# A change to a kernel

A Trainium2 kernel in Tile. Each change is traced through the code before it is run; then its result is given, and at the end why.

## The kernel

This version passes the check below. Parts that the changes do not touch are left out, as marked.

~~~python
import math
from contextlib import ExitStack
import concourse.bass as bass
import concourse.tile as tile
from concourse import mybir
from concourse.masks import make_identity
from concourse._compat import with_exitstack
F32 = mybir.dt.float32
BF16 = mybir.dt.bfloat16
F16 = mybir.dt.float16
F8 = mybir.dt.float8e4
I32 = mybir.dt.int32
# ... lines 13 to 15 left out
PSUM = bass.MemoryType.PSUM
DRAM = bass.MemoryType.DRAM
P = 128
# ... lines 19 to 21 left out
BLOCKS = (52, 100, 220, 180, 130, 100)
# ... lines 23 to 30 left out
def _edges_below(n, E, N):
    f = math.sqrt(min(n, N) / N)
    return E * f, Z_SIGMA * math.sqrt(E * f * (1.0 - f))
def _edges_between(lo, hi, E, N):
    p = math.sqrt(min(hi, N) / N) - math.sqrt(lo / N)
    return E * p + Z_SIGMA * math.sqrt(E * p * (1.0 - p))
# ... lines 37 to 64 left out
):
# ... lines 66 to 73 left out
    NP = NT * P
    T = (E + P - 1) // P
# ... lines 76 to 79 left out
    assert NT % LG == 0 and FO == FI and 2 * FO == FH and E % 16 == 0 and sum(BLOCKS) == T
# ... lines 81 to 92 left out
    for tb in BLOCKS:
        offs.append(offs[-1] + tb * P)
    NB = len(BLOCKS)
# ... lines 96 to 111 left out
    k_of = [math.ceil(_edges_between(lo, hi, E, N) / P) for lo, hi in zip(first_of, first_of[1:])]
# ... lines 113 to 126 left out
    dram = ctx.enter_context(tc.tile_pool(name="fdram", bufs=1, space=DRAM))
    tab_h = dram.tile([NP, 3 * FI + 4], BF16, name="tab_h")
    tab_t = dram.tile([NT, P, FH], F32, name="tab_t")
    tab_r = dram.tile([NP, 3 * FH], BF16, name="tab_r")
    tab_s = dram.tile([NP, 3 * FO], BF16, name="tab_s")
    tab_a = dram.tile([H4, P, NT, P // 2], BF16, name="tab_a")
    xq = dram.tile([NP, FO], F32, name="xq")
    assert all(tb % 2 == 0 for tb in BLOCKS)
    kept = [tb // 2 + 1 for tb in BLOCKS]
# ... lines 136 to 144 left out
    with tc.tile_pool(name="pads", bufs=1) as pp:
# ... lines 146 to 159 left out
        for b, n in enumerate(kept):
# ... lines 161 to 188 left out
    at = 0
    for g0, g1 in g_of:
        m_at.append(at)
        at += g1 - g0 + 1
# ... lines 193 to 199 left out
    def bank(pool, tag, name, shape=None, bufs=None):
        t = pool.tile([P, FH], F32, tag=one_tag.get(id(pool), tag), name=name, **({"bufs": bufs} if bufs else {}))
        if shape is None:
            return t
        n = math.prod(shape)
# ... lines 205 to 207 left out
    def product(wp, pst, psm, w, rhs, put):
        k_n = w.shape[1] // P
        for m in range(w.shape[0] // P):
# ... lines 211 to 217 left out
            pm = bank(psm, "pm", "pm_w", (rhs.shape[2],))
# ... lines 219 to 223 left out
    def bias_rows(psm, b, rhs, put, *more):
        pm = bank(psm, "pm", "pm_b", (rhs.shape[2],))
# ... lines 226 to 244 left out
    def parts(v, F, put):
        hi, mid, lo = (put[:, i * F : (i + 1) * F] for i in range(3))
        nc.scalar.copy(hi, v)
        nc.vector.tensor_sub(v, v, hi)
        nc.scalar.copy(mid, v)
        nc.vector.tensor_sub(lo, v, mid)
    def merged(*lists):
        keyed = [((i + 1.0) / len(l), n, i, f) for n, l in enumerate(lists)
                 for i, f in enumerate(l)]
        return [f for _, _, _, f in sorted(keyed, key=lambda v: v[:3])]
    def build(d, A, keys, pool, psb, shared=None):
        sk, mk, r0 = keys
        work = []
        for w in range(d * WT, (d + 1) * WT):
            hold = {}
            for k in range(k_of[w]):
                r = row_of[w, k] - r0
                hots = {}
                def hot(r=r, hots=hots, i=len(work)):
                    hots[0] = pool.tile([P, P], BF16, name="hs", bufs=LOOK + 3)
                    if shared is not None and i >= shared and i % 2:
                        nc.vector.tensor_scalar(hots[0], iota_b, sk[:, r : r + 1], 0.0,
                                                op0=ALU.add, op1=ALU.is_equal)
                    else:
                        t = pool.tile([P, P], BF16, name="ht", bufs=3)
                        nc.scalar.activation(t, iota_b, AF.Abs, bias=sk[:, r : r + 1])
                        nc.scalar.activation(hots[0], t, AF.Relu, bias=one, scale=-1.0)
                    hots[1] = pool.tile([P, NT * WIN], BF16, name="hm", bufs=LOOK + 3)
                    nc.vector.tensor_scalar(hots[1], iota_w, mk[:, r : r + 1], None,
                                            op0=ALU.is_equal)
                def run(k=k, w=w, hots=hots, hold=hold):
                    if k == 0:
                        hold[0] = bank(psb, "pb", "pb", (NT * WIN,))
                    nc.tensor.matmul(hold[0], hots[0], hots[1], start=(k == 0),
                                     stop=(k == k_of[w] - 1))
                    if k == k_of[w] - 1:
                        c = (w % WT) * WIN
                        nc.vector.tensor_reduce(most[:, w : w + 1], hold[0], AX.X, ALU.max)
                        nc.scalar.copy(A[:, :, c : c + WIN],
                                       hold[0].rearrange("p (s c) -> p s c", c=WIN),
                                       saturate=True)
                        if w % WT == WT - 1:
                            nc.sync.dma_start(tab_a[d], A.bitcast(BF16))
                work.append((hot, run))
        return work
    def build_narrow(d, keys, pool, psb, copies):
        sk, mk, r0 = keys
        work = []
        held = {}
        for v in range(WT2):
            r = row_of[NW1 + (d - H1) * WT2 + v, 0] - r0
            def hot(r=r, v=v):
                i = v % 4
                if i == 0:
                    held["ht"] = pool.tile([P, 4, P], BF16, name="ht", bufs=2)
                nc.scalar.activation(held["ht"][:, i, :], iota_b, AF.Abs, bias=sk[:, r : r + 1])
                hm = pool.tile([P, NT * WIN2], BF16, name="hm", bufs=16)
                nc.vector.tensor_scalar(hm, iota_w[:, : NT * WIN2], mk[:, r : r + 1], None,
                                        op0=ALU.is_equal)
                held["hm", v] = hm
                if i == 3:
                    hs = pool.tile([P, 4, P], BF16, name="hs", bufs=5)
                    nc.scalar.activation(hs, held["ht"], AF.Relu, bias=one, scale=-1.0)
                    held["hs", v // 4] = hs
            def run(v=v):
                if v == 0:
                    held["A"] = pool.tile([P, NT, P], F8, name="A", bufs=2)
                A = held["A"]
                i = v % 2
                if i == 0:
                    held["pb"] = bank(psb, "pb", "pb", (2 * NT, WIN2))
                pb = held["pb"]
                nc.tensor.matmul(pb[:, i * NT : (i + 1) * NT, :].rearrange("p s c -> p (s c)"),
                                 held["hs", v // 4][:, v % 4, :], held.pop(("hm", v)),
                                 start=True, stop=True)
                def copy(pb=pb):
                    c = (v - 1) * WIN2
                    nc.scalar.copy(
# ... lines 323 to 329 stand in the diff
                    many = pool.tile([P, 13, P], BF16, name="many", bufs=1)
                    nc.scalar.activation(many[:, : s1 - s0, :], A[:, s0:s1, :], AF.Relu,
                                         bias=less, accum_out=most[:, at : at + 1])
                if i == 1:
                    for f in copies[:2]:
                        f()
                    del copies[:2]
                    copies.insert(0, copy)
                    if v == WT2 - 1:
                        copies.extend(lambda n=n: look(n) for n in range(len(LOOKS)))
            work.append((hot, run))
        return work
    LOOK = 4
    class Hub:
        def __init__(self, work=(), look=LOOK):
            self.look = look
            self.work, self.hot_at = [], []
            self.done = 0
            self.hot = 0
            self.passed = 0
            self.add(work)
        def add(self, work):
            for w in work:
                if isinstance(w, tuple) and w[0]:
                    self.hot_at.append(len(self.work))
                elif not isinstance(w, tuple):
                    w = (None, w)
                self.work.append(w)
        def left(self):
            return len(self.work) - self.done
        def rest(self):
            at = set(self.hot_at[: self.hot])
            return [(None if i in at else w[0], w[1])
                    for i, w in enumerate(self.work) if i >= self.done]
        def advance(self, to):
            while self.done < min(to, len(self.work)):
                if self.work[self.done][0]:
                    self.passed += 1
                while self.hot < min(self.passed + self.look, len(self.hot_at)):
                    self.work[self.hot_at[self.hot]][0]()
                    self.hot += 1
                self.work[self.done][1]()
                self.done += 1
    def sums(pool, psg, table, F, srcT, keyT, jb, h, done, deep, hub, wait=0, counts=0, todo=None, rest=0,
             wide=False, aside=()):
        W = 3 * F + (counts and counts + 1)
        ring = pool.tile([P, deep, W], BF16, name="ring", bufs=1)
        acc = {}
        ahead = 6
        hot = {}
        pair = []
        before = hub.done
        j0 = g_of[h][0] * G
        def one_hot(j):
            hot[j] = pool.tile([P, P], BF16, name="hot", bufs=ahead + 4)
            nc.vector.tensor_scalar(hot[j], iota_b, keyT[:, j - jb : j - jb + 1], None,
                                    op0=ALU.is_equal)
        def gather(j):
            nc.gpsimd.indirect_dma_start(
                out=ring[:, j % deep, :], out_offset=None, in_=table,
                in_offset=bass.IndirectOffsetOnAxis(ap=srcT[:, j - jb : j - jb + 1], axis=0),
            )
        for j in range(j0, j0 + ahead):
            one_hot(j)
        for g in range(g_of[h][0], NG):
            pg = bank(psg, "pg", "pg", (2 * F if wide else F + counts,))
            n = min(G, T - g * G)
            for k in range(n):
                j = g * G + k
                X = ring[:, j % deep, :]
                gather(j)
                if j + ahead < T:
                    one_hot(j + ahead)
                if wide:
                    nc.tensor.matmul(pg, hot[j], X[:, : 2 * F], start=(k == 0), stop=False)
                    nc.tensor.matmul(pg[:, :F], hot[j], X[:, 2 * F :], start=False,
                                     stop=(k == n - 1))
# ... lines 407 to 413 left out
                at = j - j0 + 1
                if at > wait:
                    hub.advance(before + math.ceil((len(hub.work) - before) * (at - wait)
                                                   / (T - j0 - wait - rest)))
                while len(pair) < 2 and todo:
                    pair.append([todo.pop(0), 0])
                for i, t in enumerate(list(pair)):
# ... lines 421 to 423 left out
                    if next(t[0], None) is None:
                        pair.remove(t)
                if aside and next(aside[0], None) is None:
                    aside.pop(0)
            for d in range(h, NT):
# ... lines 429 to 439 left out
                if g == g1:
                    todo.append(done(d, acc.pop(d)))
        while aside:
            for _ in aside.pop(0):
                pass
        for t in [t for t, _ in pair] + list(todo):
            for _ in t:
                pass
        del todo[:]
    def dense(ss, block, rows, F, psd, done, extra=0, wide=False, own=None):
        hold = {}
        def run(s):
# ... lines 452 to 467 left out
            if s == ss[-1]:
                done(hold[0])
# ... lines 470 to 482 left out
    def kept_row(b, t, whole, half):
# ... lines 484 to 486 left out
        nc.vector.tensor_scalar(t, t, -(BLOCKS[b] / 2.0 - 1.0), None, op0=ALU.add)
        nc.vector.tensor_tensor(t, t, half, op=ALU.max)
    def segments():
# ... lines 490 to 492 left out
        for b, tb in enumerate(BLOCKS):
            t0 = offs[b] // P
            for flat, put in ((sflat, srcI), (dflat, dstI)):
                nc.sync.dma_start(
                    put[:, t0 : t0 + tb],
                    flat[offs[b] : offs[b + 1]].rearrange("(p t) -> p t", t=tb),
                )
        for _ in range(60):
# ... lines 501 to 504 left out
        for b, tb in enumerate(BLOCKS):
            t0 = offs[b] // P
            sl_ = slice(t0, t0 + tb)
            nc.vector.memset(same[:, t0 : t0 + 1], 0.0)
            nc.vector.tensor_copy(rows_df[:, b : b + 1], dstF[:, t0 : t0 + 1])
            nc.vector.tensor_copy(rows_dl[:, b : b + 1], dstF[:, t0 + tb - 1 : t0 + tb])
# ... lines 511 to 538 left out
    As = [bpool.tile([P, NT, P], F8, name="A0", bufs=1)]
    part0 = sum(k_of[:WT]) * PART0 // 100
    made = Hub(build(0, As[0], (sk1, mk1, 0), bpool, psb1, part0))
    with ExitStack() as pro:
        pst = pro.enter_context(tc.tile_pool(name="pst0", bufs=3, space=PSUM))
        psm = pro.enter_context(tc.tile_pool(name="psm0", bufs=3, space=PSUM))
# ... lines 545 to 607 left out
        sel = [ep.tile([P, n], F32, name=f"sel{c}")
               for c, n in enumerate((RB1, *(NC - 1) * (RB * P - RB1,)))]
# ... lines 610 to 626 left out
        pc = bank(psm, "pm", "pc_c", (NC,))
# ... lines 628 to 655 left out
        def row_begins(b0, b1, cs):
            pa = bank(psm, "pm", "pa", (RB, 2))
# ... lines 658 to 665 left out
        def check_room():
            pr_ = bank(psm, "pm", "pr_s", (NC * P,))
# ... lines 668 to 687 left out
        def window_rows(b):
            mk = mk1 if b < RB1 // P else mkR
            got = []
            for flat in (dflat, sflat):
# ... lines 692 to 696 left out
                got.append(t)
            f = ep.tile([P, 2, P], F32, name="wrowf", bufs=2)
            nc.vector.tensor_scalar(f[:, 0, :], got[0], atF[:, b, 1:2], None, op0=ALU.subtract)
            nc.vector.tensor_copy(f[:, 1, :], got[1])
# ... lines 701 to 734 left out
        def tail_keys():
# ... lines 736 to 740 left out
            pb = bank(psm, "pm", "pb_f", (nw,))
# ... lines 742 to 786 left out
        def products1():
            yield from product(ep, pst, psm, W1_self, w2p, Wa)
            yield from product(ep, pst, psm, W1_neigh, w2p, Wb)
            yield from bias_rows(psm, b1c, w2p, crow, b2p)
# ... lines 791 to 805 left out
        for g in range(len(groups)):
# ... lines 807 to 809 left out
            next(steps, None)
# ... lines 811 to 814 left out
        for _ in steps:
            pass
# ... lines 817 to 820 left out
        made.advance(part0)
# ... lines 822 to 827 left out
    with ExitStack() as on:
        pst = on.enter_context(tc.tile_pool(name="pst1", bufs=1, space=PSUM))
        psm = on.enter_context(tc.tile_pool(name="psm1", bufs=1, space=PSUM))
        psg = on.enter_context(tc.tile_pool(name="psg1", bufs=2, space=PSUM))
        psd = on.enter_context(tc.tile_pool(name="psd1", bufs=2, space=PSUM))
        wk = on.enter_context(tc.tile_pool(name="fl1", bufs=2))
        def h0_row(s):
            return Z1[:, s, :]
        def done1(d, acc):
            r = rmean[:, d : d + 1]
            nc.vector.tensor_copy(deg[:, d : d + 1], acc[:, FI : FI + 1])
            nc.vector.tensor_scalar_max(r, acc[:, FI : FI + 1], 1.0)
            nc.vector.reciprocal(r, r)
            o = only[:, d : d + 1]
            nc.vector.tensor_scalar(o, acc[:, FI + 1 : FI + 2], float(P), None, op0=ALU.mult)
            nc.vector.tensor_add(o, o, acc[:, FI + 2 : FI + 3])
            m1 = wk.tile([P, FI], F32, name="m1")
            nc.scalar.activation(m1, acc[:, :FI], AF.Copy, scale=r)
            yield 1
            yield 1
            yield 1
            pt = bank(pst, "pt", "pt_m", (2 * KI, P))
            for k in range(KI):
                for part in range(3):
                    c = part * FI + k * P
                    nc.tensor.matmul(pt[:, k, :], Z1[:, d, c : c + P], ident_b,
                                     start=(part == 0), stop=(part == 2))
            for k in range(KI):
                nc.tensor.transpose(pt[:, KI + k, :], m1[:, k * P : (k + 1) * P], ident)
            th = wk.tile([P, 2 * KI, P], F32, name="th")
            nc.scalar.copy(th, pt)
            nc.sync.dma_start(tab_t[d].rearrange("p (k n) -> p k n", n=P), th)
            yield 1
            yield 1
            yield 1
            yield 1
            ph = bank(psm, "pm", "pm_hp")
            for k in range(KI):
                nc.tensor.matmul(ph, th[:, k, :], Wa[:, k, :], start=(k == 0), stop=False)
            yield 1
            for k in range(KI):
                nc.tensor.matmul(ph, th[:, KI + k, :], Wb[:, k, :], start=False,
                                 stop=(k == KI - 1))
            hp = wk.tile([P, FH], F32, name="hpf")
            nc.vector.tensor_add(hp, ph, crow)
            nc.scalar.activation(hp, hp, AF.Relu)
            nc.sync.dma_start(tab_p[d * P : (d + 1) * P, :], hp)
        todo = []
        As.append(wk.tile([P, NT, P], F8, name="A1", bufs=1))
        builds = [None] + [build(d, As[d % 2], (sk1, mk1, 0), bpool, psb1) for d in range(1, H1)]
        denses = [dense(range(NT), lambda s, A=As[d % 2]: A[:, s, :], h0_row, FI, psd,
                        lambda acc, d=d: todo.append(done1(d, acc)), extra=3)
                  for d in range(H1)]
        work = []
        for d in range(H1):
            work += merged(denses[d], builds[d + 1]) if d + 1 < H1 else denses[d]
        hub = Hub(made.rest() + work)
        sums(wk, psg, tab_h, FI, srcT, keyT, JC * P, H1, done1, 14, hub, counts=3, todo=todo, rest=24,
             aside=[segments()])
    layer1.close()
    def node_rows(pool, psm):
        def t(w=NT, dt=F32):
            return pool.tile([P, w], dt, name="nr%d" % next(names))
        names = iter(range(99))
        inc, exc, end, beg = t(), t(), t(), t()
        nc.vector.tensor_tensor_scan(inc, deg, deg, 0.0, op0=ALU.add, op1=ALU.max)
        nc.vector.tensor_sub(exc, inc, deg)
        diff = t(P)
        nc.gpsimd.iota(diff, pattern=[[1, P]], base=0, channel_multiplier=-1,
                       allow_small_or_imprecise_dtypes=True)
        nc.vector.tensor_scalar(diff, diff, 0.0, None, op0=ALU.is_gt)
        ones = t(P)
        nc.vector.memset(ones, 1.0)
        ps = bank(psm, "pm", "ps_n", (NT,))
        nc.tensor.matmul(ps, ones, exc, start=True, stop=False)
        nc.tensor.matmul(ps, diff, deg, start=False, stop=True)
        nc.vector.tensor_copy(beg, ps)
        nc.vector.tensor_add(end, beg, deg)
        d1, has = t(), t()
        nc.vector.tensor_scalar(d1, deg, 1.0, None, op0=ALU.add)
        nc.vector.reciprocal(rgcn, d1)
        nc.vector.tensor_scalar(has, deg, 0.0, None, op0=ALU.is_gt)
        yield
# ... lines 911 to 917 stand in the diff
            nc.vector.scalar_tensor_tensor(ok, q, 0.0, has, op0=ALU.is_ge, op1=ALU.mult)
            nc.vector.scalar_tensor_tensor(ok, beg, float(offs[b + 1]), ok, op0=ALU.is_lt,
                                           op1=ALU.mult)
            nc.vector.tensor_mul(q, q, ok)
            yield
            nc.vector.tensor_scalar(pI, q, 1.0 / tb, None, op0=ALU.mult)
            nc.vector.tensor_copy(pF, pI)
            nc.vector.scalar_tensor_tensor(t_, pF, -float(tb), q, op0=ALU.mult, op1=ALU.add)
            nc.vector.tensor_scalar(off, t_, 0.0, None, op0=ALU.is_lt)
            nc.vector.tensor_sub(pF, pF, off)
            nc.vector.scalar_tensor_tensor(t_, off, float(tb), t_, op0=ALU.mult, op1=ALU.add)
            yield
            nc.vector.tensor_scalar(off, t_, float(tb), None, op0=ALU.is_ge)
            nc.vector.tensor_add(pF, pF, off)
            nc.vector.scalar_tensor_tensor(t_, off, -float(tb), t_, op0=ALU.mult, op1=ALU.add)
            yield
            kept_row(b, t_, pI, off)
            nc.vector.scalar_tensor_tensor(t_, t_, float(P), pF, op0=ALU.mult, op1=ALU.add)
            yield
            nc.vector.scalar_tensor_tensor(off, pF, float(tb), beg, op0=ALU.mult,
                                           op1=ALU.subtract)
            nc.vector.tensor_scalar(off, off, -float(offs[b]), None, op0=ALU.is_ge)
            nc.vector.tensor_scalar(pF, pF, float(kept[b] * P + 1), None, op0=ALU.add)
            nc.vector.tensor_sub(pF, pF, t_)
            nc.vector.tensor_mul(pF, pF, off)
            nc.vector.tensor_add(t_, t_, pF)
            yield
            nc.vector.tensor_scalar(t_, t_, float(run_at[b]), None, op0=ALU.add)
            nc.vector.tensor_sub(off, only, t_)
            nc.vector.tensor_mul(off, off, lone)
            nc.vector.tensor_add(t_, t_, off)
            nc.vector.tensor_scalar(t_, t_, -z, None, op0=ALU.add)
            nc.vector.tensor_mul(t_, t_, ok)
            nc.vector.tensor_scalar(rows_of[b], t_, z, None, op0=ALU.add)
            yield
        for k in range(4):
            over = t()[:1, :]
            nc.vector.memset(over, 0.0)
            if k % 2:
                nc.vector.tensor_tensor(over[:, H1 : NT - 1], lim[:, k, H1 : NT - 1],
                                        beg[:1, H1 + 1 :], op=ALU.is_lt)
            else:
                nc.vector.tensor_tensor(over[:, H1:], lim[:, k, H1:], beg[:1, H1:], op=ALU.is_gt)
            nc.vector.tensor_reduce(bad[:1, 4 + k : 5 + k], over, AX.X, ALU.max)
    span3 = ctx.enter_context(tc.tile_pool(name="span3", bufs=1))
    jb = g_of[H3][0] * G
    srcE = span3.tile([P, T - jb], I32, name="srcE")
    nc.scalar.dma_start(srcE, stash_e[0, :, jb - JC * P : T - JC * P].bitcast(I32))
    keyE = span3.tile([P, T - jb], F32, name="keyE")
    nc.scalar.dma_start(keyE, stash_e[1, :, jb - JC * P : T - JC * P])
    acc3 = [span3.tile([P, FH], F32, name=f"acc3_{d}") for d in range(H3)]
    begun = set()
    def add3(d, v):
        if d in begun:
            nc.vector.tensor_add(acc3[d], acc3[d], v)
        else:
            begun.add(d)
            nc.scalar.copy(acc3[d], v)
    with tc.tile_pool(name="fl2c", bufs=1) as ck, ExitStack() as late:
        pst = psm = late.enter_context(tc.tile_pool(name="pst2", bufs=3, space=PSUM))
        one_tag[id(pst)] = "pw"
        psd = late.enter_context(tc.tile_pool(name="psd2", bufs=2, space=PSUM))
        psb = late.enter_context(tc.tile_pool(name="psb2", bufs=2, space=PSUM))
        psr = late.enter_context(tc.tile_pool(name="psr2", bufs=1, space=PSUM))
        usA = ck.tile([P, KI, FH], F32, name="usA")
        usB = ck.tile([P, KI, FH], F32, name="usB")
        un = ck.tile([P, KH, FH], F32, name="unf")
        skR = ck.tile([P, RB * P - RB1], F32, name="skR")
        mkR = ck.tile([P, RB * P - RB1], F32, name="mkR")
        nc.scalar.dma_start(skR, stash_k[:, 0, RB1:])
        nc.scalar.dma_start(mkR, stash_k[:, 1, RB1:])
        keepT = ck.tile([P, NB, P], F32, name="keepTf")
        contT = ck.tile([P, NB, P], F32, name="contTf")
        xmore = late.enter_context(tc.tile_pool(name="xrows2", bufs=3))
        def chains():
            for b in range(NB):
                rows = bank(pst, "pt", "rowsf", (2, P))
                for i, v in enumerate((rows_df, rows_dl)):
                    nc.tensor.transpose(rows[:, i, :], v[:, b : b + 1].to_broadcast([P, P]),
                                        ident)
                yield
                rl = wk.tile([P, P], F32, name="rl")
                nc.vector.tensor_copy(rl, rows[:, 1, :])
                nc.vector.tensor_tensor(keepT[:, b, 1:], rl[:, 1:], rl[:, : P - 1],
                                        op=ALU.is_equal)
                nc.vector.tensor_tensor(contT[:, b, 1:], rows[:, 0, 1:], rl[:, : P - 1],
                                        op=ALU.is_equal)
                for v in (keepT, contT):
                    nc.vector.memset(v[:, b, 0:1], 0.0)
                yield
        def products2(wp):
            wfc = load_w(wp, W_fc, KH, FO, "wfcf")
            b1c, b2c, b3c, b4c = (load_col(wp, b, f"col{i}")
                                  for i, b in enumerate((b1, b2, b3, b4)))
# ... lines 1012 to 1018 left out
            def prod(w, rhs, put):
                return product(wp, pst, psm, w, rhs, put)
# ... lines 1021 to 1027 left out
            yield from bias_rows(psm, b1c, us, b1r)
            yield from bias_rows(psm, b2c, V, b2r, b1r)
            yield from bias_rows(psm, b4c, wfc, b4r, bfc)
            yield from bias_rows(psm, b3c, B4, qrow, b2r)
            nc.vector.tensor_add(qrow[:, :FO], qrow[:, :FO], b4r)
        wk = late.enter_context(tc.tile_pool(name="fl2", bufs=2))
        top = late.enter_context(ExitStack())
        wpool = top.enter_context(tc.tile_pool(name="fw2", bufs=1))
        def carry(b, last):
# ... lines 1037 to 1048 left out
                    op0=ALU.mult, op1=ALU.max,
                )
                nc.vector.tensor_mul(cT[:, k, :], seg[:, :P], contT[:, b, :])
                yield
            fix = wk.tile([P, FH], F32, name="fixf", bufs=1)
            nc.gpsimd.indirect_dma_start(
                out=fix, out_offset=None, in_=rows2[0 : run_at[b] + n_of[b] - P, :],
                in_offset=bass.IndirectOffsetOnAxis(ap=fixI[:, b : b + 1], axis=0),
            )
            for _ in range(4):
                yield
            pc = bank(psm, "pm", "pcf")
            for k in range(KH):
                nc.tensor.transpose(pc[:, k * P : (k + 1) * P], cT[:, k, :], ident)
            for _ in range(3):
                yield
            nc.vector.tensor_tensor(fix, fix, pc, op=ALU.max)
            nc.sync.dma_start(runs[b][n_of[b] - P :, :], fix)
            for _ in range(4):
                yield
        def totals(d):
            tots = []
            for b in range(b_of[d][0], b_of[d][1] + 1):
                t = wk.tile([P, FH], F32, name="tot", bufs=4)
                nc.gpsimd.indirect_dma_start(
                    out=t, out_offset=None, in_=rows2[0 : run_at[b] + n_of[b], :],
                    in_offset=bass.IndirectOffsetOnAxis(ap=rows_of[b][:, d : d + 1], axis=0),
                )
                tots.append(t)
            th = wk.tile([P, 2 * KI, P], F32, name="th2", bufs=4)
            nc.scalar.dma_start(th, tab_t[d].rearrange("p (k n) -> p k n", n=P))
            return tots, th
        def own2(pm, th, w, k0):
            for k in range(KI):
                nc.tensor.matmul(pm, th[:, k0 + k, :], w[:, k, :], start=(k0 + k == 0), stop=False)
        def done2(d, tail=False):
            tots, th = totals(d)
            if tail:
                pm = bank(psm, "pm", "pm_prf")
                own2(pm, th, usA, 0)
                own2(pm, th, usB, KI)
            for _ in range(6 if len(tots) == 1 else 10):
                yield
            hm = tots[0]
            for t in tots[1:]:
                tc.keep_in_program_order(nc.vector.tensor_tensor(hm, hm, t, op=ALU.max))
            yield
            pt = bank(pst, "pt", "pt_hTf", (KH, P))
            for j in range(KH):
                turned = nc.tensor.transpose(pt[:, j, :], hm[:, j * P : (j + 1) * P], ident)
                if j == 0:
                    tc.keep_in_program_order(turned)
            yield
            hT = wk.tile([P, KH, P], F32, name="hTf")
            nc.scalar.copy(hT, pt)
            yield
            if not tail:
                pm = bank(psm, "pm", "pm_prf")
                own2(pm, th, usA, 0)
                yield
                own2(pm, th, usB, KI)
                yield
            for c in range(KH):
                nc.tensor.matmul(pm, hT[:, c, :], un[:, c, :], start=False, stop=(c == KH - 1))
                if c == 1:
                    yield
            yield
            yield
            yield
            r3 = early_pool[0].tile([P, 3 * FH], BF16, name="r3", bufs=2 * BATCH + 1)
            hi, mid, lo = (r3[:, i * FH : (i + 1) * FH] for i in range(3))
            nc.scalar.copy(hi, pm)
            yield
            nc.tensor.matmul(pm, minus_b, hi, start=False, stop=True, skip_group_check=True)
            yield
            nc.scalar.copy(mid, pm)
            yield
# ... lines 1126 to 1132 stand in the diff
                    early_products()
            yield
        BATCH = 4
        ready = []
        early = Hub()
        early_pool = []
        summed = []
        def take_sums():
            while summed:
                add3(*summed.pop(0))
        def early_products():
            batch = dict(ready)
            ss = sorted(batch)
            ready.clear()
# ... lines 1147 to 1153 stand in the diff
                             lambda s: batch[s], FH, psd, lambda v, d=d: summed.append((d, v)),
                             own=d)
                def then(w):
                    take_sums()
# ... lines 1158 to 1164 stand in the diff
            [w for d in ds for w in build_narrow(d, (skR, mkR, RB1), wk, psb, copies)]
            for ds in (range(H1, H3), range(H3, H4))
        )
        hub = Hub(first + rest, 12)
        def step(put, held, st, row):
            nc.vector.scalar_tensor_tensor(put, held, st, row, op0=ALU.mult, op1=ALU.max)
        def stored(b, r0, rows):
            n = rows.shape[1]
            nc.sync.dma_start(
                runs[b][r0 * P : (r0 + n) * P, :].rearrange("(g p) f -> p g f", p=P), rows)
        tiles, begun2, begun_at = [], 0, 0
        ends = []
        now = []
        at = 0
        for b in reversed(range(NB)):
            tb = BLOCKS[b]
            t0 = offs[b] // P
            run = psr.tile([P, FH], F32, name="run")
            for s0 in range(0, tb, G2):
                X = (xmore if at // G2 % 2 else xpool).tile([P, G2, FH], F32, name="X2")
                for k in range(G2):
                    t = t0 + s0 + k
                    nc.gpsimd.indirect_dma_start(
                        out=X[:, k, :], out_offset=None, in_=tab_p,
                        in_offset=bass.IndirectOffsetOnAxis(ap=srcI[:, t : t + 1], axis=0),
                    )
                    row, st = X[:, k, :], same[:, t : t + 1]
                    if s0 + G2 >= tb:
                        step(row, X[:, 0, :] if k else run, st, row)
                        if k:
                            stored(b, s0 // 2, X)
                    elif k == 0 and s0:
                        step(run, run, st, row)
                    elif k:
                        held = run if s0 else X[:, 0, :]
                        if s0 == 0:
                            step(run, held, st, row)
                        step(X[:, 0, :], row, st, held)
                        if s0:
                            step(run, run, st, row)
                        stored(b, s0 // 2, X[:, :1, :])
                    at += 1
                    if at > 8:
# ... lines 1208 to 1213 stand in the diff
                        top.close()
                        early_pool.append(
                            top.enter_context(tc.tile_pool(name="early3", bufs=1)))
                    if at <= EARLY_AT:
                        hub.advance(math.ceil(len(first) * max(0, at - 16) / (EARLY_AT - 16)))
# ... lines 1219 to 1227 stand in the diff
                    if (tiles and not ends and at >= begun_at + 11
                            and begun2 < NT * (at - FIRST_AT) / (T - 20 - FIRST_AT)):
# ... lines 1230 to 1242 stand in the diff
        while tiles or now:
            if tiles and len(now) < 2:
                now.append(done2(tiles.pop(0), True))
            for g in list(now):
                if next(g, 0) == 0:
                    now.remove(g)
        for f in copies:
            f()
        early.advance(len(early.work))
        take_sums()
        nc.vector.tensor_scalar(most[:, :NW1], most[:, :NW1], less, None, op0=ALU.add)
        nc.vector.tensor_reduce(bad[:, 3:4], most, AX.X, ALU.max)
        nc.vector.tensor_scalar(bad[:, 3:4], bad[:, 3:4], 0.0, None, op0=ALU.is_gt)
    upto2.close()
    def stream(pool, chunks):
        got = {}
        where = {(d, s): i for i, (d, s0, s1) in enumerate(chunks) for s in range(s0, s1)}
        def load(i):
            if i >= len(chunks):
                return
            d, s0, s1 = chunks[i]
            got[i] = pool.tile([P, 7, P], F8, name="ac", bufs=5)
            t = got[i][:, : s1 - s0, :]
            nc.scalar.dma_start(t.bitcast(BF16), tab_a[d, :, s0:s1, :])
        for i in range(4):
            load(i)
        def block(d, s):
            i = where[d, s]
            if s == chunks[i][1]:
                load(i + 4)
            return got[i][:, s - chunks[i][1], :]
        return block
    def resident(pool, table, F, s0, s1):
        zt = pool.tile([P, s1 - s0, 3 * F], BF16, name=f"zt{s0}", bufs=1)
        nc.sync.dma_start(zt, table[s0 * P : s1 * P, :].rearrange("(c p) f -> p c f", p=P))
        return {s: zt[:, s - s0, :] for s in range(s0, s1)}
    with ExitStack() as on:
        psd = on.enter_context(tc.tile_pool(name="psd3", bufs=2, space=PSUM))
        psg = on.enter_context(tc.tile_pool(name="psg3", bufs=3, space=PSUM))
        psm = on.enter_context(tc.tile_pool(name="psm3", bufs=2, space=PSUM))
        zk = on.enter_context(tc.tile_pool(name="fz4", bufs=1))
        Z4 = {}
        z4_kept = ((13, 20), (20, 27), (27, 34), (34, 41), (41, 45))
        z4_late = ((0, 7), (7, 13), (45, NT))
        for s0, s1 in z4_kept:
            zt = zk.tile([P, s1 - s0, 3 * FO], BF16, name=f"zt{s0}", bufs=1)
            Z4.update({s: zt[:, s - s0, :] for s in range(s0, s1)})
        with tc.tile_pool(name="fl3", bufs=2) as wk:
            def done3(d, acc):
                q = wk.tile([P, FH], F32, name="q", bufs=2)
                if d < H3:
                    nc.vector.tensor_add(q, acc, acc3[d])
                    nc.vector.scalar_tensor_tensor(q, q, rgcn[:, d : d + 1], qrow,
                                                   op0=ALU.mult, op1=ALU.add)
                else:
                    if d in Z3:
                        z = Z3[d]
                    else:
                        z = wk.tile([P, 3 * FH], BF16, name="zown", bufs=2)
                        nc.sync.dma_start(z, tab_r[d * P : (d + 1) * P, :])
                        yield 1
                        yield 1
                        yield 1
                    own = bank(psm, "pm", "pm_own")
                    for part in range(3):
                        nc.tensor.matmul(own, ident_b, z[:, part * FH : (part + 1) * FH],
                                         start=(part == 0), stop=(part == 2))
                    yield 1
                    nc.vector.tensor_add(acc, acc, own)
                    nc.vector.scalar_tensor_tensor(q, acc, rgcn[:, d : d + 1], qrow,
                                                   op0=ALU.mult, op1=ALU.add)
                q3 = Z4[d] if d in Z4 else wk.tile([P, 3 * FO], BF16, name="q3")
                parts(q[:, FO:], FO, q3)
                nc.sync.dma_start(tab_s[d * P : (d + 1) * P, :], q3)
                nc.sync.dma_start(xq[d * P : (d + 1) * P, :], q[:, :FO])
                yield 1
            late = ((EARLY[1], 44), (44, NT), (0, EARLY[0]))
            Z3 = {}
            for s0, s1 in late:
                Z3.update(resident(wk, tab_r, FH, s0, s1))
            block = stream(wk, [(d, s0, s1) for d in range(H3) for s0, s1 in late])
            todo = []
            work = []
            for d in range(H3):
                work += dense([s for s0, s1 in late for s in range(s0, s1)], lambda s, d=d: block(d, s), lambda s: Z3[s], FH, psd,
                              lambda acc, d=d: todo.append(done3(d, acc)), own=d)
            sums(wk, psg, tab_r, FH, srcE, keyE, jb, H3, done3, 11, Hub(work), wait=14, todo=todo)
        settle(zk, on.enter_context(tc.tile_pool(name="flp", bufs=1, space=PSUM)))
        with tc.tile_pool(name="fl4", bufs=2) as wk:
# ... lines 1332 to 1350 left out
            todo = []
            parts4 = []
            for d in range(H4):
                parts4.append(dense([s for s0, s1 in order for s in range(s0, s1)],
                                    lambda s, d=d: block(d, s), lambda s: Z4[s], FO, psd,
                                    lambda acc, d=d: todo.append(done4(d, acc)), wide=True))
# ... lines 1357 to 1360 left out
            hub.advance(2 * nk)
            for s0, s1 in z4_late:
                Z4.update(resident(wk, tab_s, FO, s0, s1))
            sums(wk, psg, tab_s, FO, srcE, keyE, jb, H4, done4, 14, hub, wait=4, todo=todo,
# ... lines 1365 to 1388 left out
):
# ... lines 1390 to 1397 left out
    T = (E + P - 1) // P
# ... lines 1399 to 1408 left out
    dram = ctx.enter_context(tc.tile_pool(name="dram", bufs=1, space=DRAM))
    pst = ctx.enter_context(tc.tile_pool(name="pst", bufs=2, space=PSUM))
    psm = ctx.enter_context(tc.tile_pool(name="psm", bufs=4, space=PSUM))
# ... lines 1412 to 1431 left out
    before = const.tile([P, P], F32, name="before")
    nc.vector.tensor_scalar(before, diff, 0.0, None, op0=ALU.is_gt)
# ... lines 1434 to 1446 left out
    with tc.tile_pool(name="edges", bufs=1) as ep:
# ... lines 1448 to 1477 left out
        with tc.tile_pool(name="sort", bufs=1) as sp:
# ... lines 1479 to 1545 left out
    with tc.tile_pool(name="cm", bufs=1) as cp:
# ... lines 1547 to 1591 left out
    with tc.tile_pool(name="ln", bufs=3) as lp:
# ... lines 1593 to 1653 left out
    def carry(last, run, F, op):
        with tc.tile_pool(name="carry", bufs=1) as cp:
# ... lines 1656 to 1660 left out
            pc = psm.tile([P, F], F32, tag="pm", name="pc")
# ... lines 1662 to 1687 left out
    def total(pool, run, i, F, bufs=6):
# ... lines 1689 to 1704 left out
    def self_part():
        with tc.tile_pool(name="self", bufs=2) as sp:
            for i0 in range(0, NT, 4):
# ... lines 1708 to 1714 left out
                for c in range(KH):
                    pm = psm.tile([P, 4, P], F32, tag="pm", name="pm_self")
# ... lines 1717 to 1725 left out
    def weight_products():
        with tc.tile_pool(name="wt", bufs=1) as wp:
# ... lines 1728 to 1732 left out
            def product(w, rhs, put):
                for m in range(KH):
# ... lines 1735 to 1742 left out
                    pm = psm.tile([P, f], F32, tag="pm", name="pm_w")
# ... lines 1744 to 1753 left out
            pq = psm.tile([P, FH], F32, tag="pm", name="pq")
            bias_rows(pq, b3c, B4)
            nc.scalar.copy(qrow, pq)
            pb = psm.tile([P, FO], F32, tag="pm", name="pb")
# ... lines 1758 to 1763 left out
            pv = psm.tile([P, FH], F32, tag="pm", name="pv")
# ... lines 1765 to 1788 left out
    def node_rows():
        with tc.tile_pool(name="nr", bufs=1) as np_:
            c = np_.tile([P, NT], F32, name="c")
            nc.vector.tensor_copy(c, hist)
            inc = np_.tile([P, NT], F32, name="inc")
            nc.vector.tensor_tensor_scan(inc, c, c, 0.0, op0=ALU.add, op1=ALU.max)
            exc = np_.tile([P, NT], F32, name="exc")
            nc.vector.tensor_sub(exc, inc, c)
            ps = psh.tile([P, NT], F32, tag="ph", name="ps")
            nc.tensor.matmul(ps, ones, exc, start=True, stop=False)
            nc.tensor.matmul(ps, before, c, start=False, stop=True)
            last = np_.tile([P, NT], F32, name="last")
            nc.vector.scalar_tensor_tensor(last, c, -1.0, ps, op0=ALU.add, op1=ALU.add)
            bound = np_.tile([P, P - 1], F32, name="bound")
            nc.gpsimd.iota(bound, pattern=[[T, P - 1]], base=T, channel_multiplier=0,
                           allow_small_or_imprecise_dtypes=True)
            ge = np_.tile([P, NT, P - 1], BF16, name="ge")
            nc.vector.tensor_tensor(
                ge, bound[:, None, :].to_broadcast([P, NT, P - 1]),
                last[:, :, None].to_broadcast([P, NT, P - 1]), op=ALU.is_le,
            )
            pe = np_.tile([P, NT], F32, name="pe")
            nc.vector.tensor_reduce(pe, ge, AX.X, ALU.add)
            row = np_.tile([P, NT], F32, name="row")
            nc.vector.tensor_scalar(row, last, float(P), -float(ZROW), op0=ALU.mult, op1=ALU.add)
            nc.vector.scalar_tensor_tensor(
                row, pe, -float(P * T - 1), row, op0=ALU.mult, op1=ALU.add
            )
            has = np_.tile([P, NT], F32, name="has")
            nc.vector.tensor_scalar(has, c, 0.0, None, op0=ALU.is_gt)
            nc.vector.tensor_mul(row, row, has)
            nc.vector.tensor_scalar(S_end, row, float(ZROW), None, op0=ALU.add)
            d = np_.tile([P, NT], F32, name="d")
            nc.vector.tensor_scalar_max(d, c, 1.0)
            nc.vector.reciprocal(rmean, d)
            d1 = np_.tile([P, NT], F32, name="d1")
            nc.vector.tensor_scalar(d1, c, 1.0, None, op0=ALU.add)
            nc.vector.reciprocal(rgcn, d1)
# ... lines 1827 to 1833 left out
    node_rows()
    with tc.tile_pool(name="l1", bufs=2) as wk:
        for i in range(NT):
# ... lines 1837 to 1839 left out
            pm = psm.tile([P, KH, P], F32, tag="pm", name="pm_h1")
# ... lines 1841 to 1846 left out
            ph = psm.tile([P, FH], F32, tag="pm", name="pm_hp")
# ... lines 1848 to 1854 left out
    for i in range(NT):
        pm = psm.tile([P, FH], F32, tag="pm", name="pm_ps")
# ... lines 1857 to 1860 left out
    with tc.tile_pool(name="x2", bufs=6) as xp:
        aggregate(xp, tab_hp, run_h, FH, 2, ALU.max)
    with tc.tile_pool(name="l2", bufs=2) as wk:
        for i in range(NT):
            hm = total(wk, run_h, i, FH)
            hT = transposed(wk, hm, KH, "hT")
            pm = psm.tile([P, FH], F32, tag="pm", name="pm_pr")
# ... lines 1868 to 1872 left out
    with tc.tile_pool(name="x3", bufs=6) as xp:
        aggregate(xp, tab_pr, run_h, FH, 2, ALU.add)
    with tc.tile_pool(name="l3", bufs=3) as wk:
# ... lines 1876 to 1886 left out
    with tc.tile_pool(name="x4", bufs=6) as xp:
        aggregate(xp, tab_q, run_i, FO, 4, ALU.add)
    with tc.tile_pool(name="l4", bufs=3) as wk:
# ... lines 1890 to 1922 left out
~~~

## The check

Each version is built for the chip and then run in the instruction-level simulator with its race detector on. The run must end, and the outputs must be finite and agree with the reference within bounds. A version can fail by a data race, a semaphore race, a deadlock, NaN or inf, wrong values, a read of memory that it has not written, or a refusal by the build. The simulator fills memory that was never written with NaN and refuses most reads of bytes that still belong to an earlier tile. Tile gives a tile its slot at its first write; tiles of one tag take their slots in the order in which the code first writes them, while other ready work may be reordered; a deadlock over slots is found when the kernel is built. The race detector takes semaphore waits and drains, with what follows from them, as order. Queue order serves between TensorE's matmuls and transposes, except in the row-tile case below; on another engine it does not order a compute instruction's write after an earlier compute instruction's read, whatever the distance. It also counts as data races, when nothing orders them, two engines on one PSUM bank and 32-partition quadrant, reads included; two matmuls from different row tiles of one tiling mode into one bank and quadrant; and two Pool instructions in which different Q7 cores both read or both write the same 16 partitions, the cores being counted from each operand's start partition. A wait on an engine's compute instruction covers its earlier compute instructions. Most reads of SBUF or PSUM bytes last written under another tensor's name are refused, padding included.

## Change 1, to the kernel above

~~~diff
--- before.py
+++ after.py
@@ -323,7 +323,7 @@
                         A[:, :, c : c + 2 * WIN2].rearrange("p s (i c) -> p i s c", c=WIN2),
                         pb.rearrange("p (i s) c -> p i s c", s=NT), saturate=True)
                     if v == WT2 - 1:
-                        nc.sync.dma_start(tab_a[d], A.bitcast(BF16))
+                        nc.scalar.dma_start(tab_a[d], A.bitcast(BF16))
                 def look(n):
                     s0, s1 = LOOKS[n]
                     at = NW1 + len(LOOKS) * (d - H1) + n
@@ -911,7 +911,7 @@
         q, ok, pF, t_, off, lone = t(), t(), t(), t(), t(), t()
         nc.vector.tensor_scalar(lone, deg, 1.0, None, op0=ALU.is_equal)
         pI = t(NT, I32)
-        for b, tb in enumerate(BLOCKS):
+        for b, tb in reversed(list(enumerate(BLOCKS))):
             z = float(run_at[b] + kept[b] * P)
             nc.vector.tensor_scalar(q, end, float(offs[b + 1]), -1.0 - offs[b], op0=ALU.min,
                                     op1=ALU.add)
@@ -1126,7 +1126,7 @@
             nc.tensor.matmul(pm, minus_b, mid, start=False, stop=True, skip_group_check=True)
             yield
             nc.scalar.copy(lo, pm)
-            nc.sync.dma_start(tab_r[d * P : (d + 1) * P, :], r3)
+            nc.scalar.dma_start(tab_r[d * P : (d + 1) * P, :], r3)
             if EARLY[0] <= d < EARLY[1]:
                 ready.append((d, r3))
                 if len(ready) == BATCH or d == EARLY[0]:
@@ -1147,7 +1147,7 @@
             for d in range(H3):
                 got = {}
                 def load(d=d, got=got):
-                    got[0] = early_pool[0].tile([P, BATCH, P], F8, name="ae", bufs=LOOK + 3)
+                    got[0] = early_pool[0].tile([P, BATCH, P], F8, name="ae", bufs=16)
                     nc.sync.dma_start(got[0][:, : len(ss), :].bitcast(BF16),
                                       tab_a[d, :, ss[0] : ss[-1] + 1, :])
                 work = dense(ss, lambda s, got=got: got[0][:, s - ss[0], :],
@@ -1158,7 +1158,10 @@
                     w()
                 early.add([(load, work[0])] + [lambda w=w, i=i: then(w) if i == len(work) - 2 else w()
                                                for i, w in enumerate(work[1:])])
-        todo = [chains(), node_rows(wk, psm)]
+        todo = [chains()]
+        finding = node_rows(wk, psm)
+        for _ in range(7):
+            next(finding)
         steps = products2(wpool)
         copies = []
         first, rest = (
@@ -1208,6 +1211,8 @@
                         next(steps, None)
                         if todo and next(todo[0], 0) == 0:
                             todo.pop(0)
+                    if at >= 130 and at % 12 == 0:
+                        next(finding, None)
                     if at == MADE_AT:
                         for _ in steps:
                             pass
@@ -1219,9 +1224,7 @@
                     else:
                         hub.advance(len(first) + math.ceil(
                             len(rest) * (at - EARLY_AT) / (T - 100 - EARLY_AT)))
-                    free = at <= T - 12
-                    if free:
-                        early.advance(early.done + math.ceil(early.left() / 32))
+                    early.advance(early.done + math.ceil(early.left() / 32))
                     if s0 + k > 2 and ends and next(ends[0], 0) == 0:
                         ends.pop(0)
                         tiles += [d for d in reversed(range(NT)) if b_of[d][0] == last_b]
@@ -1230,13 +1233,15 @@
                         begun_at = at
                         now.append(done2(tiles.pop(0)))
                         begun2 += 1
-                    for g in list(now) if free else ():
+                    for g in list(now):
                         if next(g, 0) == 0:
                             now.remove(g)
             end = carry(b, X[:, 1, :])
             next(end)
             ends.append(end)
             last_b = b
+        for _ in finding:
+            pass
         for _ in end:
             pass
         tiles += [d for d in reversed(range(NT)) if b_of[d][0] == 0]
~~~

### Trace

1. The hunks in order.
 - `build_narrow.copy`: the store of `A` (F8 viewed as BF16) into `tab_a[d]` moves from the sync queue to the scalar queue.
 - `node_rows`: the loop over `BLOCKS` runs b = 5..0; touches `q, ok, pF, t_, off, pI, rows_of[b]`.
 - `done2`: the store of `r3` into `tab_r` moves to the scalar queue.
 - `early_products.load`: tag `ae`, `[P, 4, P]` F8, goes from LOOK + 3 = 7 to 16 slots.
 - `todo` keeps only `chains()`; `finding = node_rows(wk, psm)` is advanced seven times at once.
 - Main loop: `next(finding, None)` at multiples of 12 from `at` = 132.
 - `free` is removed, so `early` and `now` also advance in the last 12 trips.
 - `for _ in finding: pass` follows the loop.

2. Store of `A`. Is a scalar-queue DMA legal, and does anything order it after the last ACT copy? Source and destination are both BF16 views, so there is no cast, and the Trainium skill's DMA page restricts casts, not plain copies, to the GpSimd path. The copy that fills `A` and the DMA both sit on ACT, but issue order alone would not show that the bytes have landed. Tile tracks the read of `A` after its write and makes the wait. Readers of `tab_a[d]` are `load` (sync) and later `stream` (scalar); these are accesses to a tracked DRAM tile, and the store is still written at the same place in the code. Closed by that dependency, which follows tensor bytes and not queues.

3. Store of `r3`. `hi`, `mid` and `lo` are ACT copies into `r3`, then the ACT DMA reads all of it. The next user of the slot waits for the DMA's completion and for the `early` matmuls, because the release depends on all accessors. `tab_r` is gathered and made resident only in the layer 3 scope. The DMA is traced after `nc.scalar.copy(lo, pm)`, so its ACT-side wait points backward in the stream and makes no cycle.

4. Reversed blocks. Does one block feed the next? Trip b = 5 begins with `tensor_scalar(q, end, ...)`; `ok` comes from `q, has`; `pI` from `q`; `pF` from `pI`; `t_` from `pF, q`; `off` from `t_`. Each scratch tile is written in the trip before it is read there. `lone`, `only`, `beg`, `end` and `has` are not altered by the loop. `kept_row` shows its last two lines on `t`, and the left-out lines take `b, t, whole, half`. The result goes to `rows_of[b]` alone. The order does not change values.

5. Count of yields. There is one after `has`. Within a block they follow `tensor_mul(q, q, ok)`, the `off` correction of `t_`, the second correction, the product with P, the addition of `pF`, and the `rows_of[b]` write: six. All blocks give 1 + 6 * 6 = 37 yields. Seven calls give 1 + 6, so `rows_of[5]` is written before the loop, and none of the seven plain `next` calls can raise StopIteration.

6. Are later rows written before `totals` reads them? A gather traced before the write would see unwritten or old bytes, as Tile follows program order. Blocks 5, 4, 3, 2, 1, 0 hold 100, 130, 180, 220, 100, 52 rows; they end at `at` = 100, 230, 410, 630, 730, 782.
 - b = 4: calls at 132, 144, 156, 168, 180, 192. Done at 192; needed after 230.
 - b = 3: 204 to 264; needed after 410.
 - b = 2: 276 to 336; needed after 630.
 - b = 1: 348 to 408; b = 0: 420 to 480.
 - The call at 492 runs the `over` checks and ends; later calls return None.

 `totals(d)` reads blocks from `b_of[d][0]` upward, and `tiles` receives d only when `b_of[d][0] == last_b`, after that block's `carry` ended. A tile straddling 4 and 5 therefore waits for block 4. Every read is preceded, with a margin of at least 38 trips.

7. Does the early start of `node_rows` read something not yet defined? `wk` (`fl2`) and `psm` are entered above `todo`; `deg` and `only` were written by `done1`, drained at the end of `sums`. The lines from the old `todo` to the loop are shown and assign none of its names. `chains` shares no tile with it: it writes `rows`, `keepT`, `contT` and `rl`. Each `nr%d` is its own tag, so the longer lives block no other tile.

8. `chains` alone in `todo`: twelve yields from `at` = 9 end near 21, before `carry` of block 5 reads `contT` at 100.

9. PSUM slots. `pst = psm` has three slots under tag `pw`. `ps_n` is first now, read by `tensor_copy(beg, ps)` before the first yield, so it frees at once. With `free` gone, `done2` keeps stepping near the end. The non-tail `pm` spans about ten yields while starts are at least 11 trips apart. In the tail loop `len(now) < 2` bounds new starts, and the carry is drained before it. No slot cycle appears.

10. `r3` slots. Nine are kept, a batch of four in `ready` and a batch in `early`. Would stepping `done2` in the last 12 trips add an `r3` beyond nine? `early.advance` runs in those same trips, so held batches drain at least as far as before; eight held leave one free. `take_sums` follows `then` as printed.

11. `ae` growth: 16 * 512 = 8192 B against 3584 B, so +4608 B per partition in `early3`. That pool opens after `top.close()` releases the `fw2` weights. `r3` takes 9 * 3072 = 27648 B if FH = 512, so the two make 35840 B. The `fw2` sizes are mostly left out and a total cannot be formed; this remains a small risk. Additional `ae` slots cannot create a wait for an `ae` slot.

12. Weighing. No race, stale read or slot cycle follows from the printed lines. The riskiest new access is the gather through `rows_of[b]` in `totals`; it is closed by the count `at` = 192 against 230 for block 4 and by the seven calls for block 5. The remaining doubt is the 4608 B in `early3`. The forecast is a pass.

Verdict before the run: it passes the check (chance of passing: 83 in 100).

### Result

The version passed the check.

## Why change 1 passed

A near version read memory that it had not written, or went out of bounds:

~~~text
RuntimeError: Attempt to read data for sbuf tensor rows_of5_129 (id: 31) accessed memory that's uninitialized
~~~

From that version to this one:

~~~diff
--- before.py
+++ after.py
@@ -1161,5 +1161,5 @@
         todo = [chains()]
         finding = node_rows(wk, psm)
-        for _ in range(6):
+        for _ in range(7):
             next(finding)
         steps = products2(wpool)
~~~

The weak place is the first gather through `rows_of[5]`. Blocks run backwards, so block 5's tiles enter `tiles` first, once its `carry` ends; that carry starts after `at` = 100. `totals` then reads `rows_of[b][:, d : d + 1]`. The generator is not called in the loop before `at` = 132.

`node_rows` yields once after `has` and six times per block, and the write `nc.vector.tensor_scalar(rows_of[b], t_, z, ...)` lies just before the sixth. With the reversed loop, block 5 needs 1 + 6 = 7 calls, which `for _ in range(7)` gives.

The near version made six calls. It stopped at the yield after `nc.vector.tensor_add(t_, t_, pF)`, leaving the write to the call at 132. Its message names `rows_of5_129` as uninitialized. The reader was likely the gather in `totals`, reached before 132; the message does not name the instruction, and `FIRST_AT` is not printed.

Block 4 takes the calls 132 to 192 and is needed only after `at` = 230; later margins are wider. The deciding rule comes from the code (yield count) and the message (a read of bytes not yet written is refused). A pass here says nothing of the chip by itself: not run.

The trace in hindsight. The forecast was right. Step 5 decided it: "Seven calls give 1 + 6, so `rows_of[5]` is written before the loop", and the near version's failure with six calls confirms that count. Step 6 carried it to the other blocks; its ends 100, 230, 410, 630, 730, 782, its calls 132 to 492 and the margin of 38 recount correctly. Step 11's sum of 4608 B is right, but the space total rested on left-out lines, as did step 4 on `kept_row`'s first lines and step 10 on how the batches of `r3` drain. The pass settles that `early3` fits and that the build finds no slot deadlock.

To carry over. When a generator that fills per-block tables is spread over a loop, count its yields up to each table's write and compare that call with the first trip that reads the table, above all for the calls made before the loop.
